# A change to a kernel

A Trainium2 kernel in raw Bass. Each change is traced through the code before it is run; then its result is given, and at the end why.

## The inputs

From the reference program:

~~~python
kernel_name = 'mk_adaln_d1_jaxref_r8_c5f8dd'
~~~

The reference program's inputs, by name, type and shape:

~~~text
L0_attn_x: float32 [8, 256, 128]
L0_attn_Wq: float32 [128, 64]
L0_attn_Wk: float32 [128, 64]
L0_attn_Wv: float32 [128, 64]
L0_attn_Wo: float32 [64, 128]
L0_attn_bo: float32 [128]
L0_attn_Wg: float32 [128, 1]
L0_attn_bg: float32 [1]
L0_attn_decay_param: float32 [1]
L0_ffn_gate_w: float32 [8, 128]
L0_ffn_shared_gate: float32 [256, 128]
L0_ffn_shared_up: float32 [256, 128]
L0_ffn_shared_down: float32 [128, 256]
L0_ffn_r_gate: float32 [8, 256, 128]
L0_ffn_r_up: float32 [8, 256, 128]
L0_ffn_r_down: float32 [8, 128, 256]
L0_c: float32 [8, 128]
L0_wmod: float32 [128, 768]
~~~

## The kernel

This version passes the check below. Parts that the changes do not touch are left out, as marked.

~~~python
from contextlib import ExitStack
import concourse.bass as bass
from concourse import mybir
F32 = mybir.dt.float32
BF16 = mybir.dt.bfloat16
I32 = mybir.dt.int32
ACT = mybir.ActivationFunctionType
ALU = mybir.AluOpType
AX_X = mybir.AxisListType.X
P = 128
B, L, D = 8, 256, 128
M = 64
F, E = 256, 8
FB = F // P
TPB = L // P
NT = B * TPB
NV = NT + E - 1
ROW = 2 * D + 1
G, TG = 4, NT // 4
BG = B // G
RING = 4
OG = -(-(NV + 4) // RING)
CHUNKS = [(0, 1), (1, 2), (2, 4), (4, 8), (8, 12), (12, 16)]
GATE_BANK, UP_BANK = (0, 2, 5), (1, 3, 4)
CHUNK_BANK = (4, 5, 6, 4, 5, 6)
EPS = 1e-5
DECAY_MIN, DECAY_MAX = 0.9, 0.999
ds = bass.ds
def adaln_block(nc, x, proj, row, c, modin, w_gu, w_down, out):
    sorted_rows = nc.dram_tensor("sorted_rows", (NT * P, ROW), F32).ap()
    gate_rows = nc.dram_tensor("gate_rows", (B, 2 * D), F32).ap()
    with ExitStack() as ctx:
        def sb(name, shape, dt=F32):
            return ctx.enter_context(nc.sbuf_tensor(name, shape, dt))
        def sem(name):
            return ctx.enter_context(nc.semaphore(name))
        bank = [ctx.enter_context(nc.psum_tensor(f"bank{i}", [P, 512], F32)) for i in range(8)]
        x_all = sb("x_all", [P, NT, D])
        projs = sb("projs", [M, 4 * D])
        rowb = sb("rowb", [P, D + 2])
        c_in = sb("c_in", [P, B])
        mods = sb("mods", [P, 6 * D + 1 + E])
        wgu = sb("wgu", [P, (E + 1) * 2 * F])
        wdn = sb("wdn", [P, (E + 1) * FB * D])
        c_t = c_in[:]
        wmod = mods[:, 0:6 * D]
        wg_col = mods[:, 6 * D:1 + 6 * D]
        gate_w = mods[:, 1 + 6 * D:1 + 6 * D + E]
        onef = sb("onef", [P, 2 * P])
        ident = sb("ident", [P, 2 * P])
# ... lines 51 to 57 left out
        before = sb("before", [P, NV])
# ... lines 59 to 62 left out
        first0 = sb("first0", [P, E * NT])
        mhalf = sb("mhalf", [P, NT])
        eps = sb("eps", [P, TPB])
        sigs = sb("sigs", [P, 9])
        warm = sb("warm", [P, 1])
        siluc = sb("siluc", [P, 8])
        decay = sb("decay", [P, 1])
        decay_pow = sb("decay_pow", [P, 3 * P])
        shsc = sb("shsc", [P, 4, B])
        gneg = sb("gneg", [B, 2 * D])
        gabs = sb("gabs", [B, 2 * D])
        gsign = sb("gsign", [B, 2 * D])
        grow = sb("grow", [B, 2 * D])
        gab = sb("gab", [P, B, 2 * D])
        ga_first = sb("ga_first", [P, 2, D])
        gabo = sb("gabo", [P, B, D])
        a_sb = sb("a_sb", [P, D])
        wvo = sb("wvo", [P, D])
        wvog = sb("wvog", [P, B * (D + 2)])
        st1 = sb("st1", [P, NT, 6])
        mv1 = sb("mv1", [P, NT, 2])
        ve1 = sb("ve1", [P, NT])
        rstd1 = sb("rstd1", [P, NT])
# ... lines 86 to 101 left out
        pay = sb("pay", [P, NT, ROW])
# ... lines 103 to 126 left out
        acts = [sb(f"acts{s}", [P, FB * 512]) for s in range(2)]
        shg = [sb(f"shg{s}", [P, 512]) for s in range(2)]
        rows = sb("rows", [P, NT, ROW])
        xs_all = sb("xs_all", [P, NT * P])
        routed = sb("routed", [P, NT * D])
        w_now = [sb(f"w_now{k}", [P, 2 * F]) for k in range(RING)]
        sge = [sb(f"sge{s}", [P, F]) for s in range(2)]
        acte = [sb(f"acte{s}", [P, F]) for s in range(2)]
        y = [sb(f"y{k}", [P, D]) for k in range(RING)]
        c_landed, row_in, mod_in, proj_in = sem("c_landed"), sem("row_in"), sem("mod_in"), sem("proj_in")
        x_in = [sem(f"x_in{i}") for i in range(4)]
        shared_in, routed_in = sem("shared_in"), sem("routed_in")
        scattered = sem("scattered")
        base_out = sem("base_out")
        rows_in = [sem(f"rows_in{n}") for n in range(len(CHUNKS))]
        added = [sem(f"added{k}") for k in range(RING)]
        const_step, const_ready = sem("const_step"), sem("const_ready")
        sig_ready, setup_step = sem("sig_ready"), sem("setup_step")
        silu_ready, mod_done, mod_ready = sem("silu_ready"), sem("mod_done"), sem("mod_ready")
        merge_done, merge_ready = sem("merge_done"), sem("merge_ready")
        grow_ready, ga_done, ga_ready = sem("grow_ready"), sem("ga_done"), sem("ga_ready")
        grow_out, gab_in = sem("grow_out"), sem("gab_in")
        wg_ready, wvog_ready, gabo_ready = sem("wg_ready"), sem("wvog_ready"), sem("gabo_ready")
        decay_ready = sem("decay_ready")
        stat1_ready, ve1_ready, rstd1_ready = sem("stat1_ready"), sem("ve1_ready"), sem("rstd1_ready")
        xn1_ready, t1_done, h_ready = sem("xn1_ready"), sem("t1_done"), sem("h_ready")
        q_done, q_ready, vo_done, vo_ready = sem("q_done"), sem("q_ready"), sem("vo_done"), sem("vo_ready")
        gate_step, gate2_step = sem("gate_step"), sem("gate2_step")
        s_done, p_ready, y_done = sem("s_done"), sem("p_ready"), sem("y_done")
        xb_ready, x1_ready, st2_step = sem("xb_ready"), sem("x1_ready"), sem("st2_step")
        mv2_ready, ve2_step, rstd2_ready = sem("mv2_ready"), sem("ve2_step"), sem("rstd2_ready")
        xn2_ready, t2_done, h2_ready = sem("xn2_ready"), sem("t2_done"), sem("h2_ready")
        logit_done, top_ready, score_ready = sem("logit_done"), sem("top_ready"), sem("score_ready")
        t3_done, xs_ready, gb_in = sem("t3_done"), sem("xs_ready"), sem("gb_in")
        route_step, hot_ready, rank_done = sem("route_step"), sem("hot_ready"), sem("rank_done")
        pos_ready, visits_ready = sem("pos_ready"), sem("visits_ready")
# ... lines 163 to 168 left out
        block = ctx.enter_context(nc.Block())
        x_tiles = x.rearrange("b (t p) d -> p (b t) d", p=P)
        out_tiles = out.rearrange("b (t p) d -> p (b t) d", p=P)
        out_rows = out.rearrange("b l d -> (b l) d")
        sorted_tiles = sorted_rows.rearrange("(j p) c -> p j c", p=P)
        SH = E * 2 * F
        SHD = E * FB * D
        @block.sync
        def _(sp):
            sp.dma_start(c_in[:], c).then_inc(c_landed, 16)
            sp.dma_start(mods[:], modin).then_inc(mod_in, 16)
            for i in range(4):
                sp.dma_start(x_all[:, 4 * i:4 * i + 4, :], x_tiles[:, 4 * i:4 * i + 4, :]).then_inc(x_in[i], 16)
            sp.dma_start(wgu[:, SH:], w_gu[:, SH:]).then_inc(shared_in, 16)
            sp.dma_start(wdn[:, SHD:], w_down[:, SHD:]).then_inc(shared_in, 16)
            sp.wait_ge(grow_ready, 1)
            sp.dma_start(gate_rows, grow[:]).then_inc(grow_out, 16)
            sp.wait_ge(grow_out, 16)
            sp.dma_start(gab[:].rearrange("p b d -> p (b d)"),
                         gate_rows.rearrange("b d -> (b d)").partition_broadcast(P)).then_inc(gab_in, 16)
            sp.dma_start(wgu[:, 0:SH], w_gu[:, 0:SH]).then_inc(routed_in, 16)
            sp.dma_start(wdn[:, 0:SHD], w_down[:, 0:SHD]).then_inc(routed_in, 16)
            sp.wait_ge(gab_in, 16)
            for t in range(TPB):
                sp.dma_start(pay[:, t:NT:TPB, D:2 * D], gab[:, :, D:2 * D]).then_inc(gb_in, 16)
            def base(g):
                sp.wait_ge(base_ready, g + 1)
                sp.dma_start(out_tiles[:, g * TG:(g + 1) * TG, :], x1[:, g * TG:(g + 1) * TG, :]).then_inc(base_out, 16)
            base(0)
            base(1)
            sp.wait_ge(scattered, 16 * NT)
            for n, (lo, hi) in enumerate(CHUNKS):
                sp.dma_start(rows[:, lo:hi, :], sorted_tiles[:, lo:hi, :]).then_inc(rows_in[n], 16)
            base(2)
            base(3)
            sp.wait_ge(base_out, 16 * G)
            for k in range(RING):
                sp.wait_ge(added[k], 16 * (NT // RING))
        @block.gpsimd
        def _(pool):
            nc.gpsimd.memset(onef[:], 1.0).then_inc(const_step, 1)
            pool.wait_ge(const_step, 1)
            nc.gpsimd.affine_select(out=ident[:], in_=onef[:], compare_op=ALU.is_equal, fill=0.0, base=0,
                                    pattern=[[-1, 2 * P]], channel_multiplier=1)
# ... lines 213 to 215 left out
            nc.gpsimd.memset(upto_self[:], -1.0).then_inc(const_step, 1)
            pool.wait_ge(const_step, 3)
            nc.gpsimd.affine_select(out=upto_self[:], in_=upto_self[:], compare_op=ALU.is_ge, fill=0.0, base=0,
                                    pattern=[[-1, P]], channel_multiplier=1)
            nc.gpsimd.iota(rev_i[:], pattern=[[-1, E]], base=E, channel_multiplier=0)
# ... lines 221 to 223 left out
            nc.gpsimd.iota(row_i[:], pattern=[[0, E - 1]], base=0, channel_multiplier=1)
            nc.gpsimd.iota(pay[:, :, 2 * D:ROW].bitcast(I32), pattern=[[P, NT]], base=0,
                           channel_multiplier=1)
            nc.gpsimd.memset(first0[:], 1.0).then_inc(const_step, 1)
            pool.wait_ge(const_step, 4)
            nc.gpsimd.tensor_copy(rev[:], rev_i[:])
            nc.gpsimd.tensor_copy(tile_end[:], tile_end_i[:])
# ... lines 231 to 238 left out
            def rstd_first(part, lo, hi):
                pool.wait_ge(stat1_ready, part + 1)
                nc.gpsimd.tensor_scalar(ve1[:, lo:hi], mv1[:, lo:hi, 1], EPS, None, ALU.add).then_inc(ve1_ready, 1)
                pool.wait_ge(ve1_ready, part + 1)
                nc.gpsimd.tensor_tensor(rstd1[:, lo:hi], ve1[:, lo:hi], mhalf[:, lo:hi], ALU.pow).then_inc(rstd1_ready, 1)
            wv = wvog[:].rearrange("p (b n) -> p b n", b=B)
            def weights(b):
                if b < 2:
                    pool.wait_ge(ga_ready, 1)
                    ga = ga_first[:, b, :]
                else:
                    pool.wait_ge(gab_in, 16)
                    ga = gab[:, b, 0:D]
                nc.gpsimd.tensor_tensor(wv[:, b, 0:D], ga, wvo[:], ALU.mult).then_inc(wvog_ready, 1)
            def residual(b):
                nc.gpsimd.tensor_tensor(gabo[:, b, :], gab[:, b, 0:D], rowb[:, 0:D], ALU.mult).then_inc(gabo_ready, 1)
                pool.wait_ge(gabo_ready, b + 1)
                nc.gpsimd.tensor_tensor(
                    xb[:, b * L:(b + 1) * L].rearrange("p (t d) -> p t d", t=TPB), x_all[:, b * TPB:(b + 1) * TPB, :],
                    gabo[:, b:b + 1, :].to_broadcast([P, TPB, D]), ALU.add).then_inc(xb_ready, 1)
            def rstd(b):
                s = b % 2
                pool.wait_ge(mv2_ready, b + 1)
                nc.gpsimd.tensor_tensor(ve2[s][:], mv2[s][:, :, 1], eps[:, 0:TPB], ALU.add).then_inc(ve2_step, 1)
                pool.wait_ge(ve2_step, b + 1)
                nc.gpsimd.tensor_tensor(rstd2[s][:], ve2[s][:], mhalf[:, 0:TPB], ALU.pow).then_inc(rstd2_ready, 1)
            rstd_first(0, 0, 4)
            pool.wait_ge(mod_in, 16)
            nc.gpsimd.tensor_copy(wv[:, :, D], wg_col.to_broadcast([P, B])).then_inc(wg_ready, 1)
            pool.wait_ge(merge_ready, 1)
            weights(0)
            weights(1)
            rstd_first(1, 4, 8)
            rstd_first(2, 8, NT)
            pool.wait_ge(row_in, 16)
            for i in range(4):
                pool.wait_ge(x_in[i], 16)
            weights(2)
            residual(0)
            residual(1)
            rstd(0)
            for b in range(1, B):
# ... lines 281 to 286 left out
                rstd(b)
            pool.wait_ge(pos_ready, 1)
            pool.wait_ge(gb_in, 16 * TPB)
            for t in range(NT):
                if t == 0:
                    pool.wait_ge(xs_ready, B - 1)
                if t == NT - TPB:
                    pool.wait_ge(xs_ready, B)
                nc.gpsimd.indirect_dma_start(sorted_rows, bass.IndirectOffsetOnAxis(pos[:, t:t + 1], 0),
                                             pay[:, t, :], None).then_inc(scattered, 16)
            pool.wait_ge(base_out, 16 * G)
            for t in range(NT):
                pool.wait_ge(y_ready, t + 1)
                nc.gpsimd.indirect_dma_start(out_rows, bass.IndirectOffsetOnAxis(rows[:, t, 2 * D:ROW].bitcast(I32), 0),
                                             y[t % RING][:], None, compute_op=ALU.add).then_inc(added[t % RING], 16)
        @block.scalar
        def _(act):
            act.wait_ge(const_step, 1)
            nc.scalar.activation(warm[:], onef[:, 0:1], ACT.Sigmoid)
            act.dma_start(rowb[:], row.partition_broadcast(P)).then_inc(row_in, 16)
            act.dma_start(projs[:], proj).then_inc(proj_in, 16)
            act.wait_ge(c_landed, 16)
            nc.scalar.activation(sigs[:, 0:8], c_t, ACT.Sigmoid).then_inc(sig_ready, 1)
            act.wait_ge(row_in, 16)
            nc.scalar.activation(sigs[:, 8:9], rowb[:, D + 1:D + 2], ACT.Sigmoid).then_inc(sig_ready, 1)
            act.wait_ge(merge_done, 1)
            nc.scalar.copy(a_sb[:], bank[3][:, 0:D])
            nc.scalar.copy(wvo[:], bank[3][:, D:2 * D]).then_inc(merge_ready, 1)
            def h_out(b):
                act.wait_ge(t1_done, b + 1)
                if b >= 2:
                    act.wait_ge(s_done, b - 1)
                    act.wait_ge(vo_done, b - 1)
                nc.scalar.activation(h_t[b % 2][:], bank[0][:, 0:L], ACT.Identity, bias=shsc[:, 0, b:b + 1],
                                     scale=shsc[:, 1, b:b + 1]).then_inc(h_ready, 1)
            def h2_out(b):
                act.wait_ge(t2_done, b + 1)
                nc.scalar.activation(h2_all[:, b * L:(b + 1) * L], bank[5][:, 0:L], ACT.Identity,
                                     bias=shsc[:, 2, b:b + 1], scale=shsc[:, 3, b:b + 1]).then_inc(h2_ready, 1)
            def gate_out(b):
                act.wait_ge(vo_done, b + 1)
                nc.scalar.activation(gate[b % 2][:], bank[2][:].rearrange("p (t n) -> p t n", t=TPB)[:, :, D],
                                     ACT.Sigmoid, bias=rowb[:, D:D + 1]).then_inc(gate_step, 1)
            def q_out(b):
                act.wait_ge(q_done, b + 1)
                nc.scalar.copy(q_t[b % 2][:], bank[1][:, 0:L]).then_inc(q_ready, 1)
            def gate2_out(b):
                act.wait_ge(gate_step, b + 1)
                nc.scalar.activation(gate2[b % 2][:], gate[b % 2][:], ACT.Square).then_inc(gate2_step, 1)
            def score_out(b):
                act.wait_ge(top_ready, b + 1)
                nc.scalar.activation(score[b % 2][:], top[:, b * TPB:(b + 1) * TPB], ACT.Sigmoid).then_inc(score_ready, 1)
            def vo_out(b):
                s = b % 2
                act.wait_ge(gate2_step, b + 1)
                if b >= 2:
                    act.wait_ge(y_done, b - 1)
                for t in range(TPB):
                    last = nc.scalar.mul(vo[s][:, t * D:(t + 1) * D], bank[2][:, t * 256:t * 256 + D],
                                         gate2[s][:, t:t + 1])
                last.then_inc(vo_ready, 1)
            def xs_out(b):
                act.wait_ge(score_ready, b + 1)
                act.wait_ge(t3_done, b + 1)
                for t in range(TPB):
                    last = nc.scalar.mul(pay[:, b * TPB + t, 0:D], bank[7][:, t * D:(t + 1) * D],
                                         score[b % 2][:, t:t + 1])
                last.then_inc(xs_ready, 1)
            act.wait_ge(mod_ready, 1)
            for b in range(B + 3):
                if b == 0:
# ... lines 358 to 373 left out
            def shared_silu(h):
                act.wait_ge(shgu_done, h + 1)
                if h >= FB:
                    act.wait_ge(shact_ready, h - 1)
                nc.scalar.activation(sg[h % FB][:], bank[GATE_BANK[h % 3]][:], ACT.Silu).then_inc(shsilu_ready, 1)
            for h in range(G * FB):
                shared_silu(h)
            def rows_t_out(n):
                lo, hi = CHUNKS[n]
                act.wait_ge(xr_done, n + 1)
                nc.scalar.copy(xs_all[:, lo * P:hi * P], bank[CHUNK_BANK[n]][:, 0:(hi - lo) * P]).then_inc(xr_ready, 1)
            def load_weights_at(g):
                _, values = nc.values_load_multi_w_load_instructions(
                    weights_at[0:1, ds(g * RING, RING)], engines=(mybir.EngineType.Activation,),
                    min_val=0, max_val=(E - 1) * 2 * F, skip_runtime_bounds_check_because="an expert's weights' start")
                return values
            def weights_out(v, s, start):
                if not isinstance(v, int) or v >= RING:
                    act.wait_ge(gu_done, v - RING + 1)
                nc.scalar.copy(w_now[s][:], wgu[:, ds(start, 2 * F)]).then_inc(w_ready, 1)
            def silu_out(v, s):
                act.wait_ge(gu_done, v + 1)
                if not isinstance(v, int) or v >= 2:
                    act.wait_ge(act_ready, v - 1)
                nc.scalar.activation(sge[s][:], bank[s][:, 0:F], ACT.Silu).then_inc(silu_e_ready, 1)
# ... lines 399 to 428 left out
        def _(dve):
            steps = [0]
            def chain(ins, signal=setup_step):
                steps[0] += 1
                ins.then_inc(signal, 1)
                dve.wait_ge(signal, steps[0])
            def stats1(lo, hi):
                for t in range(lo, hi):
                    if t % 4 == 0:
                        dve.wait_ge(x_in[t // 4], 16)
                    last = nc.vector.bn_stats(st1[:, t, :], x_all[:, t, :])
                chain(last)
                for t in range(lo, hi):
                    last = nc.vector.bn_aggr(mv1[:, t, :], st1[:, t, :])
                last.then_inc(stat1_ready, 1)
            logits = bank[6][:, 0:NT * E].rearrange("p (t e) -> p t e", t=NT)
            def choose(lo, hi):
                n = hi - lo
                if lo == 0:
                    dve.wait_ge(const_ready, 2)
                dve.wait_ge(top_ready, hi // TPB)
                chain(nc.vector.tensor_tensor(eq[:, lo:hi, :], logits[:, lo:hi, :],
                                              top[:, lo:hi].unsqueeze(2).to_broadcast([P, n, E]), ALU.is_equal))
                chain(nc.vector.tensor_tensor(cand[:, lo:hi, :], eq[:, lo:hi, :], rev[:].unsqueeze(1).to_broadcast([P, n, E]), ALU.mult))
                chain(nc.vector.tensor_reduce(best[:, lo:hi], cand[:, lo:hi, :], AX_X, ALU.max))
                nc.vector.tensor_tensor(one_hot[:, :, lo:hi].rearrange("p e t -> p t e"), cand[:, lo:hi, :],
                                        best[:, lo:hi].unsqueeze(2).to_broadcast([P, n, E]),
                                        ALU.is_equal).then_inc(hot_ready, 1)
            dve.wait_ge(sig_ready, 1)
            nc.vector.tensor_tensor(siluc[:], sigs[:, 0:8], c_t, ALU.mult).then_inc(silu_ready, 1)
            stats1(0, 4)
            dve.wait_ge(mod_done, 1)
            graw = bank[2][0:B, 0:2 * D]
            nc.vector.tensor_scalar(gsign[:], graw, 0.0, 0.5, ALU.is_ge, ALU.subtract)
            chain(nc.vector.tensor_scalar(gneg[:], graw, -2.0, None, ALU.mult))
            chain(nc.vector.scalar_tensor_tensor(out=gabs[:], in0=graw, scalar=2.0, in1=gneg[:], op0=ALU.mult,
                                                 op1=ALU.max))
            nc.vector.scalar_tensor_tensor(out=grow[:], in0=gabs[:], scalar=0.5, in1=gsign[:], op0=ALU.max,
                                           op1=ALU.mult).then_inc(grow_ready, 1)
            dve.wait_ge(mod_done, 2)
            mod_t = bank[1][:, 0:4 * B].rearrange("p (k b) -> p k b", k=4)
            nc.vector.tensor_copy(shsc[:, 0:4:2, :], mod_t[:, 0:4:2, :])
            nc.vector.tensor_scalar(shsc[:, 1:4:2, :], mod_t[:, 1:4:2, :], 1.0, None, ALU.add).then_inc(mod_ready, 1)
            def norm1(b):
                s = b % 2
                dve.wait_ge(rstd1_ready, min(b // 2 + 1, 3))
                if b >= 2:
                    dve.wait_ge(t1_done, b - 1)
                for t in range(TPB):
                    g = b * TPB + t
                    last = nc.vector.tensor_scalar(xn1[s][:, t * D:(t + 1) * D], x_all[:, g, :], mv1[:, g, 0:1],
                                                   rstd1[:, g:g + 1], ALU.subtract, ALU.mult)
                last.then_inc(xn1_ready, 1)
            def norm2(b):
                s = b % 2
                dve.wait_ge(rstd2_ready, b + 1)
                if b >= 2:
                    dve.wait_ge(t2_done, b - 1)
                for t in range(TPB):
                    last = nc.vector.tensor_scalar(xn2[s][:, t * D:(t + 1) * D], x1[:, b * TPB + t, :],
                                                   mv2[s][:, t, 0:1], rstd2[s][:, t:t + 1], ALU.subtract, ALU.mult)
                last.then_inc(xn2_ready, 1)
            def masked(b):
                dve.wait_ge(s_done, b + 1)
                if b >= 2:
                    dve.wait_ge(y_done, b - 1)
                nc.vector.tensor_tensor(p_t[b % 2][:], bank[3][:, 0:3 * P], decay_pow[:], ALU.mult).then_inc(p_ready, 1)
            def top_logit(b):
                dve.wait_ge(logit_done, b + 1)
                nc.vector.tensor_reduce(top[:, b * TPB:(b + 1) * TPB], bank[6][:, b * TPB * E:(b + 1) * TPB * E].rearrange(
                    "p (t e) -> p t e", t=TPB), AX_X, ALU.max).then_inc(top_ready, 1)
            def attended(b):
                s = b % 2
                dve.wait_ge(y_done, b + 1)
                dve.wait_ge(xb_ready, b + 1)
                nc.vector.tensor_tensor(x1[:, b * TPB:(b + 1) * TPB, :], bank[4][:, 0:L].rearrange("p (t d) -> p t d", t=TPB),
                                        xb[:, b * L:(b + 1) * L].rearrange("p (t d) -> p t d", t=TPB), ALU.add
                                        ).then_inc(x1_ready, 1)
            def stats2(b):
                s = b % 2
                dve.wait_ge(x1_ready, b + 1)
                for t in range(TPB):
                    last = nc.vector.bn_stats(st2[s][:, t, :], x1[:, b * TPB + t, :])
                last.then_inc(st2_step, 1)
            def moments2(b):
                s = b % 2
                dve.wait_ge(st2_step, b + 1)
                for t in range(TPB):
                    last = nc.vector.bn_aggr(mv2[s][:, t, :], st2[s][:, t, :])
                last.then_inc(mv2_ready, 1)
            norm1(0)
            norm1(1)
            dve.wait_ge(sig_ready, 2)
            chain(nc.vector.tensor_scalar(decay[:], sigs[:, 8:9], DECAY_MAX - DECAY_MIN, DECAY_MIN, ALU.mult, ALU.add))
            dve.wait_ge(const_ready, 1)
            chain(nc.vector.tensor_tensor_scan(decay_pow[:, 0:2 * P], decay[:].to_broadcast([P, 2 * P]), ident[:], 0.0,
                                               ALU.mult, ALU.add))
            chain(nc.vector.tensor_copy(decay_pow[:, 2 * P:3 * P], decay_pow[:, 0:P]))
            stats1(4, 8)
            stats1(8, NT)
            for b in range(1, B + 3):
# ... lines 530 to 554 left out
            with nc.allow_low_precision(reason="whole numbers below 2^24"):
                nc.vector.tensor_reduce(pos[:], place[:].rearrange("p e t -> p t e"), AX_X, ALU.add).then_inc(pos_ready, 1)
            def visits():
                chain(nc.vector.tensor_tensor(ended[:], ends[:, 0:E - 1].unsqueeze(1).to_broadcast([P, NT - 1, E - 1]),
                                              tile_end[:].unsqueeze(2).to_broadcast([P, NT - 1, E - 1]), ALU.is_le))
                chain(nc.vector.tensor_reduce(boundary[:], ended[:], AX_X, ALU.add))
                chain(nc.vector.tensor_tensor(boundary[:], boundary[:], tiles_f[:], ALU.add))
                chain(nc.vector.tensor_tensor(passed[:], boundary[:].unsqueeze(1).to_broadcast([P, NV, NT - 1]),
                                              before[:].unsqueeze(2).to_broadcast([P, NV, NT - 1]), ALU.is_le))
                chain(nc.vector.tensor_reduce(tile[:], passed[:], AX_X, ALU.add))
                nc.vector.scalar_tensor_tensor(out=expert[:, 4:NV + 4], in0=before[:], scalar=1.0, in1=tile[:],
                                               op0=ALU.add, op1=ALU.subtract)
                chain(nc.vector.tensor_scalar(tile_start[:, 2:NV + 2], tile[:], float(P), None, ALU.mult))
                nc.vector.tensor_copy(sum_at[:, 0:NV], tile_start[:, 2:NV + 2])
                nc.vector.tensor_scalar(weights_at[:], expert[:, 4:NV + 5], float(2 * F), None, ALU.mult)
                nc.vector.tensor_copy(offsets[:, :, 0, :], tile_start[:].rearrange("p (g k) -> p g k", k=RING))
                nc.vector.tensor_scalar(offsets[:, :, 1, :], expert[:].rearrange("p (g k) -> p g k", k=RING),
                                        float(FB * D), None, ALU.mult)
                chain(nc.vector.tensor_tensor(ends_row[:], ends[:, 0:E - 1], row_f[:], ALU.subtract))
                chain(nc.vector.tensor_tensor(behind[:], ends_row[:].unsqueeze(1).to_broadcast([P, NV, E - 1]),
                                              tile_start[:, 2:NV + 2].unsqueeze(2).to_broadcast([P, NV, E - 1]), ALU.is_le))
                chain(nc.vector.tensor_reduce(owner[:], behind[:], AX_X, ALU.add))
                nc.vector.tensor_tensor(mask[:], owner[:], expert[:, 4:NV + 4], ALU.is_equal).then_inc(visits_ready, 1)
            def shared_act(h):
                g = h // FB
                dve.wait_ge(shsilu_ready, h + 1)
                if g >= 2:
                    dve.wait_ge(shdown_done, g - 1)
                nc.vector.tensor_tensor(acts[g % 2][:, (h % FB) * 512:(h % FB + 1) * 512], bank[UP_BANK[h % 3]][:],
                                        sg[h % FB][:], ALU.mult).then_inc(shact_ready, 1)
            def shared_out(g):
                s = g % 2
                dve.wait_ge(shdown_done, g + 1)
                gb = gab[:, g * BG:(g + 1) * BG, D:2 * D]
                nc.vector.tensor_tensor(
                    shg[s][:].rearrange("p (b t d) -> p b t d", b=BG, t=TPB),
                    bank[6 + s][:].rearrange("p (b t d) -> p b t d", b=BG, t=TPB),
                    gb.unsqueeze(2).to_broadcast([P, BG, TPB, D]), ALU.mult).then_inc(shg_ready, 1)
                dve.wait_ge(shg_ready, g + 1)
                nc.vector.tensor_tensor(x1[:, g * TG:(g + 1) * TG, :], x1[:, g * TG:(g + 1) * TG, :],
                                        shg[s][:].rearrange("p (t d) -> p t d", t=TG), ALU.add).then_inc(base_ready, 1)
            dve.wait_ge(gab_in, 16)
            shared_act(0)
            shared_act(1)
            visits()
            for g in range(G):
                if g + 1 < G:
                    shared_act(2 * g + 2)
                shared_out(g)
                if g + 1 < G:
                    shared_act(2 * g + 3)
            def act_out(v, s):
                dve.wait_ge(silu_e_ready, v + 1)
                if not isinstance(v, int) or v >= 2:
                    dve.wait_ge(down_done, v - 1)
                nc.vector.tensor_tensor(acte[s][:], bank[s][:, F:2 * F], sge[s][:], ALU.mult).then_inc(act_ready, 1)
            def load_places(g):
                _, values = nc.values_load_multi_w_load_instructions(
                    sum_at[0:1, ds(g * RING, RING)], engines=(mybir.EngineType.DVE,),
                    min_val=0, max_val=(NT - 1) * D, skip_runtime_bounds_check_because="a tile's start")
                return values
            def sum_out(v, s, place):
                dve.wait_ge(down_done, v + 1)
                if not isinstance(v, int) or v >= 1:
                    dve.wait_ge(sum_ready, v)
                nc.vector.scalar_tensor_tensor(out=routed[:, ds(place, D)], in0=bank[2 + s][:, 0:D],
                                               scalar=mask[:, ds(v, 1)], in1=routed[:, ds(place, D)],
                                               op0=ALU.mult, op1=ALU.add).then_inc(sum_ready, 1)
            def y_out(t, k, wave):
                if wave is not None:
                    dve.wait_ge(added[k], 16 * wave)
                if isinstance(t, int) and t == 0:
                    for n in range(len(CHUNKS)):
                        dve.wait_ge(rows_in[n], 16)
                dve.wait_ge(sum_ready, t + E)
                nc.vector.tensor_tensor(y[k][:], routed[:, ds(t * D, D)],
                                        rows[:, ds(t, 1), D:2 * D].rearrange("p a d -> p (a d)"),
                                        ALU.mult).then_inc(y_ready, 1)
            FIRST = E + 1
            act_out(0, 0)
# ... lines 635 to 637 left out
            for v in range(2, 2 + 2 * RING):
                if (v - 2) % RING == 0:
                    sums = load_places((v - 2) // RING)
                act_out(v, v % 2)
                sum_out(v - 2, v % 2, sums[(v - 2) % RING])
                if v >= FIRST:
                    y_out(v - FIRST, (v - FIRST) % RING, None)
            for v in range(2 + 2 * RING, 2 + 3 * RING):
                if (v - 2) % RING == 0:
                    sums = load_places((v - 2) // RING)
                act_out(v, v % 2)
                sum_out(v - 2, v % 2, sums[(v - 2) % RING])
                y_out(v - FIRST, (v - FIRST) % RING, (v - FIRST) // RING or None)
            with dve.Fori(3, (NV - 2) // RING) as i:
                sums = load_places(i)
                for k in range(RING):
                    v = i * RING + (2 + k)
                    act_out(v, k % 2)
                    sum_out(v - 2, k % 2, sums[k])
                    y_out(i * RING + (2 + k - FIRST), (k + 1) % RING, i + (2 + k - FIRST) // RING)
            for v in range(2 + (NV - 2) // RING * RING, NV + 2):
                if v < NV:
                    act_out(v, v % 2)
                if (v - 2) % RING == 0:
                    sums = load_places((v - 2) // RING)
                sum_out(v - 2, v % 2, sums[(v - 2) % RING])
                y_out(v - FIRST, (v - FIRST) % RING, (v - FIRST) // RING)
        @block.tensor
        def _(pe):
            pe.wait_ge(mod_in, 16)
            pe.wait_ge(silu_ready, 1)
            nc.tensor.matmul(bank[2][0:B, 0:D], siluc[:], wmod[:, 2 * D:3 * D], start=True, stop=True)
            nc.tensor.matmul(bank[2][0:B, D:2 * D], siluc[:], wmod[:, 5 * D:6 * D], start=True, stop=True).then_inc(mod_done, 1)
            for n, k in enumerate((0, 1, 3, 4)):
                last = nc.tensor.matmul(bank[1][:, n * B:(n + 1) * B], wmod[:, k * D:(k + 1) * D], siluc[:], start=True, stop=True)
            last.then_inc(mod_done, 1)
            pe.wait_ge(proj_in, 16)
            nc.tensor.matmul(bank[3][:, 0:D], projs[:, 0:D], projs[:, D:2 * D], start=True, stop=True)
            nc.tensor.matmul(bank[3][:, D:2 * D], projs[:, 2 * D:3 * D], projs[:, 3 * D:4 * D], start=True,
                             stop=True).then_inc(merge_done, 1)
            def t1(b):
                pe.wait_ge(xn1_ready, b + 1)
                if b >= 1:
                    pe.wait_ge(h_ready, b)
                for t in range(TPB):
                    last = nc.tensor.transpose(bank[0][:, t * P:(t + 1) * P], xn1[b % 2][:, t * D:(t + 1) * D], ident[:, 0:P])
                last.then_inc(t1_done, 1)
            def project(b):
                s = b % 2
                pe.wait_ge(h_ready, b + 1)
                pe.wait_ge(wvog_ready, b + 1)
                if b >= 1:
                    pe.wait_ge(vo_ready, b)
                    pe.wait_ge(q_ready, b)
                for t in range(TPB):
                    last = nc.tensor.matmul(bank[2][:, t * 256:t * 256 + D + 1], h_t[s][:, t * P:(t + 1) * P],
                                            wvog[:, b * (D + 2):b * (D + 2) + D + 1], start=True, stop=True)
                last.then_inc(vo_done, 1)
                nc.tensor.matmul(bank[1][:, 0:L], a_sb[:], h_t[s][:], start=True, stop=True).then_inc(q_done, 1)
            def scores(b):
                s = b % 2
                pe.wait_ge(q_ready, b + 1)
                if b >= 1:
                    pe.wait_ge(p_ready, b)
                nc.tensor.matmul(bank[3][:, 0:L], h_t[s][:, 0:P], q_t[s][:], start=True, stop=True)
                nc.tensor.matmul(bank[3][:, L:L + P], h_t[s][:, P:L], q_t[s][:, P:L], start=True, stop=True).then_inc(s_done, 1)
            def attend(b):
                s = b % 2
                pe.wait_ge(p_ready, b + 1)
                pe.wait_ge(vo_ready, b + 1)
                if b >= 1:
                    pe.wait_ge(x1_ready, b)
                else:
                    pe.wait_ge(ga_ready, 1)
                nc.tensor.matmul(bank[4][:, 0:D], p_t[s][:, 0:P], vo[s][:, 0:D], start=True, stop=True)
                nc.tensor.matmul(bank[4][:, D:2 * D], p_t[s][:, P:2 * P], vo[s][:, 0:D], start=True, stop=False)
                nc.tensor.matmul(bank[4][:, D:2 * D], p_t[s][:, 2 * P:3 * P], vo[s][:, D:2 * D], start=False,
                                 stop=True).then_inc(y_done, 1)
            def t2(b):
                pe.wait_ge(xn2_ready, b + 1)
                if b >= 1:
                    pe.wait_ge(h2_ready, b)
                for t in range(TPB):
                    last = nc.tensor.transpose(bank[5][:, t * P:(t + 1) * P], xn2[b % 2][:, t * D:(t + 1) * D], ident[:, 0:P])
                last.then_inc(t2_done, 1)
# ... lines 723 to 739 left out
            def shared_up(h, u):
                g, f = h // FB, h % FB
                return nc.tensor.matmul(bank[(GATE_BANK, UP_BANK)[u][h % 3]][:],
                                        wgu[:, SH + u * F + f * P:SH + u * F + (f + 1) * P],
                                        h2_all[:, g * 512:(g + 1) * 512], start=True, stop=True)
            pe.wait_ge(grow_ready, 1)
            for b in range(2):
                last = nc.tensor.matmul(bank[4][:, b * D:(b + 1) * D], ident[0:B, b:b + 1].to_broadcast([B, P]),
# ... lines 748 to 775 left out
            nc.tensor.matmul(bank[4][:, 0:NT * E], upto_self[:], hot, start=True, stop=True)
            nc.tensor.matmul(bank[4][:, NT * E:2 * NT * E], oneb[:], hot, start=True, stop=True).then_inc(rank_done, 1)
            def shared_half(h):
                if h >= 3:
                    pe.wait_ge(shact_ready, h - 2)
                shared_up(h, 0)
                if h == 2:
                    pe.wait_ge(pos_ready, 1)
                shared_up(h, 1).then_inc(shgu_done, 1)
            def shared_down(g):
                pe.wait_ge(shact_ready, g * FB + FB)
                if g == 1:
                    pe.wait_ge(xs_ready, B)
                if g >= 2:
                    pe.wait_ge(base_ready, g - 1)
                for t in range(TG):
                    for f in range(FB):
                        last = nc.tensor.matmul(bank[6 + g % 2][:, t * D:(t + 1) * D],
                                                acts[g % 2][:, f * 512 + t * P:f * 512 + (t + 1) * P],
                                                wdn[:, SHD + f * D:SHD + (f + 1) * D], start=(f == 0), stop=(f == FB - 1))
                last.then_inc(shdown_done, 1)
# ... lines 797 to 804 left out
            def t_rows(n):
                lo, hi = CHUNKS[n]
                pe.wait_ge(rows_in[n], 16)
                if n == 2:
                    pe.wait_ge(base_ready, G)
                if n >= 3:
                    pe.wait_ge(xr_ready, n - 2)
                for t in range(lo, hi):
                    last = nc.tensor.transpose(bank[CHUNK_BANK[n]][:, (t - lo) * P:(t - lo + 1) * P], rows[:, t, 0:D],
                                               ident[:, 0:P])
                last.then_inc(xr_done, 1)
            def gate_up(v, s, k, chunks, start):
                pe.wait_ge(w_ready, v + 1)
                pe.wait_ge(xr_ready, chunks)
                if not isinstance(v, int) or v >= 2:
                    pe.wait_ge(act_ready, v - 1)
                for n in range(2 * FB):
                    last = nc.tensor.matmul(bank[s][:, n * P:(n + 1) * P], w_now[k][:, n * P:(n + 1) * P],
                                            xs_all[:, ds(start, P)], start=True, stop=True)
                last.then_inc(gu_done, 1)
            def down(v, s, start):
                pe.wait_ge(act_ready, v + 1)
                if not isinstance(v, int) or v >= 2:
                    pe.wait_ge(sum_ready, v - 1)
                for f in range(FB):
                    last = nc.tensor.matmul(bank[2 + s][:, 0:D], acte[s][:, f * P:(f + 1) * P],
                                            wdn[:, ds(start + f * D, D)], start=(f == 0), stop=(f == FB - 1))
                last.then_inc(down_done, 1)
            def load_offsets(g):
                _, values = nc.values_load_multi_w_load_instructions(
                    offsets[0:1, ds(g, 1), :, :].rearrange("p a u k -> p (a u k)"), engines=(mybir.EngineType.PE,),
                    min_val=0, max_val=(NT - 1) * P,
                    skip_runtime_bounds_check_because="a count of at most NT - 1 or E - 1 ends")
                return (values[0:RING], [v.with_bounds(min_val=0, max_val=(E - 1) * FB * D) for v in values[RING:2 * RING]])
# ... lines 839 to 862 left out
def kernel(**inputs):
    import numpy as np
    import concourse.bacc as bacc
    from concourse import mybir as mb
    from concourse.bass_utils import run_bass_kernel_spmd
    a = {k: np.asarray(v) for k, v in inputs.items()}
    at, ff = "L0_attn_", "L0_ffn_"
    gates = np.concatenate([a[ff + "r_gate"], a[ff + "shared_gate"][None]])
    ups = np.concatenate([a[ff + "r_up"], a[ff + "shared_up"][None]])
    downs = np.concatenate([a[ff + "r_down"], a[ff + "shared_down"][None]])
    arrays = {
        "x": a[at + "x"],
        "proj": np.concatenate([a[at + "Wq"].T, a[at + "Wk"].T, a[at + "Wv"].T, a[at + "Wo"]], axis=1),
        "row": np.concatenate([a[at + "bo"], a[at + "bg"], a[at + "decay_param"]]),
        "c": a["L0_c"].T,
        "modin": np.concatenate([a["L0_wmod"], a[at + "Wg"], a[ff + "gate_w"].T], axis=1),
        "w_gu": np.concatenate([gates, ups], axis=1).transpose(2, 0, 1).reshape(D, -1),
        "w_down": downs.transpose(0, 2, 1).reshape(E + 1, FB, P, D).transpose(2, 0, 1, 3).reshape(P, -1),
    }
    arrays = {k: np.ascontiguousarray(v) for k, v in arrays.items()}
    nc = bacc.Bacc("TRN2", target_bir_lowering=False, num_devices=1)
    args = [nc.dram_tensor(k, v.shape, mb.dt.from_np(v.dtype), kind="ExternalInput").ap() for k, v in arrays.items()]
    out = nc.dram_tensor("out", (B, L, D), F32, kind="ExternalOutput").ap()
    adaln_block(nc, *args, out)
    return run_bass_kernel_spmd(nc, [arrays], core_ids=[0]).results[0]["out"]
~~~

## The check

Each version is built for the chip and then run in the instruction-level simulator with its race detector on. The run must end, and the outputs must be finite and agree with the reference within bounds. A version can fail by a data race, a semaphore race, a deadlock, NaN or inf, wrong values, a read of memory that it has not written, or a refusal by the build. The simulator fills memory that was never written with NaN and refuses most reads of bytes that still belong to an earlier tile.

## Change 1, to the kernel above

~~~diff
--- before.py
+++ after.py
@@ -28,7 +28,7 @@
 ds = bass.ds
 def adaln_block(nc, x, proj, row, c, modin, w_gu, w_down, out):
     sorted_rows = nc.dram_tensor("sorted_rows", (NT * P, ROW), F32).ap()
-    gate_rows = nc.dram_tensor("gate_rows", (B, 2 * D), F32).ap()
+    gate_rows = nc.dram_tensor("gate_rows", (2, B, D), F32).ap()
     with ExitStack() as ctx:
         def sb(name, shape, dt=F32):
             return ctx.enter_context(nc.sbuf_tensor(name, shape, dt))
@@ -69,11 +69,12 @@
         decay = sb("decay", [P, 1])
         decay_pow = sb("decay_pow", [P, 3 * P])
         shsc = sb("shsc", [P, 4, B])
-        gneg = sb("gneg", [B, 2 * D])
-        gabs = sb("gabs", [B, 2 * D])
-        gsign = sb("gsign", [B, 2 * D])
+        gneg = sb("gneg", [B, D])
+        gabs = sb("gabs", [B, D])
+        gsign = sb("gsign", [B, D])
         grow = sb("grow", [B, 2 * D])
-        gab = sb("gab", [P, B, 2 * D])
+        ga_all = sb("ga_all", [P, B, D])
+        gb_all = sb("gb_all", [P, B, D])
         ga_first = sb("ga_first", [P, 2, D])
         gabo = sb("gabo", [P, B, D])
         a_sb = sb("a_sb", [P, D])
@@ -133,7 +134,8 @@
         sge = [sb(f"sge{s}", [P, F]) for s in range(2)]
         acte = [sb(f"acte{s}", [P, F]) for s in range(2)]
         y = [sb(f"y{k}", [P, D]) for k in range(RING)]
-        c_landed, row_in, mod_in, proj_in = sem("c_landed"), sem("row_in"), sem("mod_in"), sem("proj_in")
+        c_landed, row_in, proj_in = sem("c_landed"), sem("row_in"), sem("proj_in")
+        mod_gate_in, mod_in = sem("mod_gate_in"), sem("mod_in")
         x_in = [sem(f"x_in{i}") for i in range(4)]
         shared_in, routed_in = sem("shared_in"), sem("routed_in")
         scattered = sem("scattered")
@@ -145,7 +147,8 @@
         silu_ready, mod_done, mod_ready = sem("silu_ready"), sem("mod_done"), sem("mod_ready")
         merge_done, merge_ready = sem("merge_done"), sem("merge_ready")
         grow_ready, ga_done, ga_ready = sem("grow_ready"), sem("ga_done"), sem("ga_ready")
-        grow_out, gab_in = sem("grow_out"), sem("gab_in")
+        grow_out = [sem("ga_out"), sem("gb_out")]
+        gab_in = [sem("ga_in"), sem("gb_all_in")]
         wg_ready, wvog_ready, gabo_ready = sem("wg_ready"), sem("wvog_ready"), sem("gabo_ready")
         decay_ready = sem("decay_ready")
         stat1_ready, ve1_ready, rstd1_ready = sem("stat1_ready"), sem("ve1_ready"), sem("rstd1_ready")
@@ -176,21 +179,25 @@
         @block.sync
         def _(sp):
             sp.dma_start(c_in[:], c).then_inc(c_landed, 16)
-            sp.dma_start(mods[:], modin).then_inc(mod_in, 16)
-            for i in range(4):
+            sp.dma_start(mods[:, 0:2 * D], modin[:, 0:2 * D]).then_inc(mod_gate_in, 16)
+            sp.dma_start(x_all[:, 0:4, :], x_tiles[:, 0:4, :]).then_inc(x_in[0], 16)
+            sp.dma_start(mods[:, 2 * D:], modin[:, 2 * D:]).then_inc(mod_in, 16)
+            for i in range(1, 4):
                 sp.dma_start(x_all[:, 4 * i:4 * i + 4, :], x_tiles[:, 4 * i:4 * i + 4, :]).then_inc(x_in[i], 16)
             sp.dma_start(wgu[:, SH:], w_gu[:, SH:]).then_inc(shared_in, 16)
             sp.dma_start(wdn[:, SHD:], w_down[:, SHD:]).then_inc(shared_in, 16)
-            sp.wait_ge(grow_ready, 1)
-            sp.dma_start(gate_rows, grow[:]).then_inc(grow_out, 16)
-            sp.wait_ge(grow_out, 16)
-            sp.dma_start(gab[:].rearrange("p b d -> p (b d)"),
-                         gate_rows.rearrange("b d -> (b d)").partition_broadcast(P)).then_inc(gab_in, 16)
+            for h in range(2):
+                sp.wait_ge(grow_ready, h + 1)
+                sp.dma_start(gate_rows[h], grow[:, h * D:(h + 1) * D]).then_inc(grow_out[h], 16)
+            for h, full in ((0, ga_all), (1, gb_all)):
+                sp.wait_ge(grow_out[h], 16)
+                sp.dma_start(full[:].rearrange("p b d -> p (b d)"),
+                             gate_rows[h].rearrange("b d -> (b d)").partition_broadcast(P)).then_inc(gab_in[h], 16)
             sp.dma_start(wgu[:, 0:SH], w_gu[:, 0:SH]).then_inc(routed_in, 16)
             sp.dma_start(wdn[:, 0:SHD], w_down[:, 0:SHD]).then_inc(routed_in, 16)
-            sp.wait_ge(gab_in, 16)
+            sp.wait_ge(gab_in[1], 16)
             for t in range(TPB):
-                sp.dma_start(pay[:, t:NT:TPB, D:2 * D], gab[:, :, D:2 * D]).then_inc(gb_in, 16)
+                sp.dma_start(pay[:, t:NT:TPB, D:2 * D], gb_all[:]).then_inc(gb_in, 16)
             def base(g):
                 sp.wait_ge(base_ready, g + 1)
                 sp.dma_start(out_tiles[:, g * TG:(g + 1) * TG, :], x1[:, g * TG:(g + 1) * TG, :]).then_inc(base_out, 16)
@@ -247,11 +254,11 @@
                     pool.wait_ge(ga_ready, 1)
                     ga = ga_first[:, b, :]
                 else:
-                    pool.wait_ge(gab_in, 16)
-                    ga = gab[:, b, 0:D]
+                    pool.wait_ge(gab_in[0], 16)
+                    ga = ga_all[:, b, :]
                 nc.gpsimd.tensor_tensor(wv[:, b, 0:D], ga, wvo[:], ALU.mult).then_inc(wvog_ready, 1)
             def residual(b):
-                nc.gpsimd.tensor_tensor(gabo[:, b, :], gab[:, b, 0:D], rowb[:, 0:D], ALU.mult).then_inc(gabo_ready, 1)
+                nc.gpsimd.tensor_tensor(gabo[:, b, :], ga_all[:, b, :], rowb[:, 0:D], ALU.mult).then_inc(gabo_ready, 1)
                 pool.wait_ge(gabo_ready, b + 1)
                 nc.gpsimd.tensor_tensor(
                     xb[:, b * L:(b + 1) * L].rearrange("p (t d) -> p t d", t=TPB), x_all[:, b * TPB:(b + 1) * TPB, :],
@@ -457,18 +464,17 @@
             dve.wait_ge(sig_ready, 1)
             nc.vector.tensor_tensor(siluc[:], sigs[:, 0:8], c_t, ALU.mult).then_inc(silu_ready, 1)
             stats1(0, 4)
-            dve.wait_ge(mod_done, 1)
-            graw = bank[2][0:B, 0:2 * D]
-            nc.vector.tensor_scalar(gsign[:], graw, 0.0, 0.5, ALU.is_ge, ALU.subtract)
-            chain(nc.vector.tensor_scalar(gneg[:], graw, -2.0, None, ALU.mult))
-            chain(nc.vector.scalar_tensor_tensor(out=gabs[:], in0=graw, scalar=2.0, in1=gneg[:], op0=ALU.mult,
-                                                 op1=ALU.max))
-            nc.vector.scalar_tensor_tensor(out=grow[:], in0=gabs[:], scalar=0.5, in1=gsign[:], op0=ALU.max,
-                                           op1=ALU.mult).then_inc(grow_ready, 1)
-            dve.wait_ge(mod_done, 2)
-            mod_t = bank[1][:, 0:4 * B].rearrange("p (k b) -> p k b", k=4)
-            nc.vector.tensor_copy(shsc[:, 0:4:2, :], mod_t[:, 0:4:2, :])
-            nc.vector.tensor_scalar(shsc[:, 1:4:2, :], mod_t[:, 1:4:2, :], 1.0, None, ALU.add).then_inc(mod_ready, 1)
+            def gate_rows_out(h):
+                dve.wait_ge(mod_done, 1)
+                graw = bank[6][0:B, h * D:(h + 1) * D]
+                nc.vector.tensor_scalar(gsign[:], graw, 0.0, 0.5, ALU.is_ge, ALU.subtract)
+                chain(nc.vector.tensor_scalar(gneg[:], graw, -2.0, None, ALU.mult))
+                chain(nc.vector.scalar_tensor_tensor(out=gabs[:], in0=graw, scalar=2.0, in1=gneg[:], op0=ALU.mult,
+                                                     op1=ALU.max))
+                ins = nc.vector.scalar_tensor_tensor(out=grow[:, h * D:(h + 1) * D], in0=gabs[:], scalar=0.5,
+                                                     in1=gsign[:], op0=ALU.max, op1=ALU.mult)
+                ins.then_inc(grow_ready, 1)
+                return ins
             def norm1(b):
                 s = b % 2
                 dve.wait_ge(rstd1_ready, min(b // 2 + 1, 3))
@@ -516,7 +522,14 @@
                 for t in range(TPB):
                     last = nc.vector.bn_aggr(mv2[s][:, t, :], st2[s][:, t, :])
                 last.then_inc(mv2_ready, 1)
+            gate_rows_out(0)
             norm1(0)
+            dve.wait_ge(mod_done, 2)
+            mod_t = bank[1][:, 0:4 * B].rearrange("p (k b) -> p k b", k=4)
+            nc.vector.tensor_copy(shsc[:, 0:4:2, :], mod_t[:, 0:4:2, :])
+            nc.vector.tensor_scalar(shsc[:, 1:4:2, :], mod_t[:, 1:4:2, :], 1.0, None, ALU.add).then_inc(mod_ready, 1)
+            dve.wait_ge(grow_ready, 1)
+            gate_rows_out(1)
             norm1(1)
             dve.wait_ge(sig_ready, 2)
             chain(nc.vector.tensor_scalar(decay[:], sigs[:, 8:9], DECAY_MAX - DECAY_MIN, DECAY_MIN, ALU.mult, ALU.add))
@@ -585,7 +598,7 @@
             def shared_out(g):
                 s = g % 2
                 dve.wait_ge(shdown_done, g + 1)
-                gb = gab[:, g * BG:(g + 1) * BG, D:2 * D]
+                gb = gb_all[:, g * BG:(g + 1) * BG, :]
                 nc.vector.tensor_tensor(
                     shg[s][:].rearrange("p (b t d) -> p b t d", b=BG, t=TPB),
                     bank[6 + s][:].rearrange("p (b t d) -> p b t d", b=BG, t=TPB),
@@ -593,7 +606,7 @@
                 dve.wait_ge(shg_ready, g + 1)
                 nc.vector.tensor_tensor(x1[:, g * TG:(g + 1) * TG, :], x1[:, g * TG:(g + 1) * TG, :],
                                         shg[s][:].rearrange("p (t d) -> p t d", t=TG), ALU.add).then_inc(base_ready, 1)
-            dve.wait_ge(gab_in, 16)
+            dve.wait_ge(gab_in[1], 16)
             shared_act(0)
             shared_act(1)
             visits()
@@ -649,10 +662,11 @@
                 sum_out(v - 2, v % 2, sums[(v - 2) % RING])
                 y_out(v - FIRST, (v - FIRST) % RING, (v - FIRST) // RING or None)
             with dve.Fori(3, (NV - 2) // RING) as i:
-                sums = load_places(i)
                 for k in range(RING):
                     v = i * RING + (2 + k)
                     act_out(v, k % 2)
+                    if k == 0:
+                        sums = load_places(i)
                     sum_out(v - 2, k % 2, sums[k])
                     y_out(i * RING + (2 + k - FIRST), (k + 1) % RING, i + (2 + k - FIRST) // RING)
             for v in range(2 + (NV - 2) // RING * RING, NV + 2):
@@ -664,12 +678,13 @@
                 y_out(v - FIRST, (v - FIRST) % RING, (v - FIRST) // RING)
         @block.tensor
         def _(pe):
+            pe.wait_ge(mod_gate_in, 16)
+            pe.wait_ge(silu_ready, 1)
+            nc.tensor.matmul(bank[6][0:B, 0:2 * D], siluc[:], wmod[:, 0:2 * D], start=True, stop=True).then_inc(mod_done, 1)
             pe.wait_ge(mod_in, 16)
-            pe.wait_ge(silu_ready, 1)
-            nc.tensor.matmul(bank[2][0:B, 0:D], siluc[:], wmod[:, 2 * D:3 * D], start=True, stop=True)
-            nc.tensor.matmul(bank[2][0:B, D:2 * D], siluc[:], wmod[:, 5 * D:6 * D], start=True, stop=True).then_inc(mod_done, 1)
-            for n, k in enumerate((0, 1, 3, 4)):
-                last = nc.tensor.matmul(bank[1][:, n * B:(n + 1) * B], wmod[:, k * D:(k + 1) * D], siluc[:], start=True, stop=True)
+            for n in range(4):
+                last = nc.tensor.matmul(bank[1][:, n * B:(n + 1) * B], wmod[:, (2 + n) * D:(3 + n) * D], siluc[:],
+                                        start=True, stop=True)
             last.then_inc(mod_done, 1)
             pe.wait_ge(proj_in, 16)
             nc.tensor.matmul(bank[3][:, 0:D], projs[:, 0:D], projs[:, D:2 * D], start=True, stop=True)
@@ -870,12 +885,13 @@
     gates = np.concatenate([a[ff + "r_gate"], a[ff + "shared_gate"][None]])
     ups = np.concatenate([a[ff + "r_up"], a[ff + "shared_up"][None]])
     downs = np.concatenate([a[ff + "r_down"], a[ff + "shared_down"][None]])
+    wmod = a["L0_wmod"]
     arrays = {
         "x": a[at + "x"],
         "proj": np.concatenate([a[at + "Wq"].T, a[at + "Wk"].T, a[at + "Wv"].T, a[at + "Wo"]], axis=1),
         "row": np.concatenate([a[at + "bo"], a[at + "bg"], a[at + "decay_param"]]),
         "c": a["L0_c"].T,
-        "modin": np.concatenate([a["L0_wmod"], a[at + "Wg"], a[ff + "gate_w"].T], axis=1),
+        "modin": np.concatenate([wmod[:, k * D:(k + 1) * D] for k in (2, 5, 0, 1, 3, 4)] + [ a[at + "Wg"], a[ff + "gate_w"].T], axis=1),
         "w_gu": np.concatenate([gates, ups], axis=1).transpose(2, 0, 1).reshape(D, -1),
         "w_down": downs.transpose(0, 2, 1).reshape(E + 1, FB, P, D).transpose(2, 0, 1, 3).reshape(P, -1),
     }
~~~

### Trace

1. The diff, in order.
- `gate_rows` becomes (2, B, D).
- `gneg`, `gabs`, `gsign` shrink to [B, D]; `gab` splits into `ga_all` and `gb_all`, [P, B, D] each.
- Semaphores: `mod_gate_in` is new; `grow_out` and `gab_in` become lists of two.
- SP: `modin` loads in two column ranges around the first x load; the gate rows go out and come back per half; `pay` takes `gb_all`.
- Pool: `weights` and `residual` read `ga_all`.
- DVE: `gate_rows_out(h)` reads bank 6; the `shsc` step moves behind `norm1(0)`; `shared_out` reads `gb_all`; `load_places(i)` moves behind the first `act_out` in the Fori.
- PE: one 256-column gate matmul into bank 6, four modulation matmuls shifted to blocks 2 to 5.
- Host: `wmod` columns reordered (2, 5, 0, 1, 3, 4).

2. Column order. Host block 0 is old 2 and block 1 is old 5, so `wmod[:, 0:2 * D]` gives old 2 in output columns 0:128 and old 5 in 128:256, as the two old matmuls did. For n = 0, 1, 2, 3 the blocks read are 2, 3, 4, 5, which are old 0, 1, 3, 4. `mod_t` therefore keeps its k order. `wg_col` at 768 and `gate_w` at 769:777 stay put, since the six blocks still total 768 columns.

3. Are the mods bytes present before they are read? The gate matmul reads columns 0:256 after `pe.wait_ge(mod_gate_in, 16)`. The others read 256:768 after `pe.wait_ge(mod_in, 16)`, and Pool's `wg_col` copy has its own `mod_in` wait. Each semaphore belongs to one DMA of 16, and the Trainium skill's DMA page says the full 16 means all data landed. Columns 0:256 and 256:777 cover the tensor. `x_in[0]` and then i = 1, 2, 3 cover all 16 x tiles once.

4. The gate matmul's legality: `siluc` [128, 8] stationary gives 8 output partitions; the moving operand is [128, 256] fp32; 1 KiB of bank 6 is written. The PSUM page's limit is one bank of 512 fp32 per matmul, so this fits.

5. Does bank 6 meet another user? Printed users are the logits (read by `top_logit` and `choose`), `bank[6 + s]` in the shared phase, and `CHUNK_BANK`. Batch 0's logits need `h2_ready`, which needs `t2_done`, then `xn2_ready` from `norm2(0)`. That stands after `gate_rows_out(1)` on the DVE. Its three PSUM readers are the gsign, gneg and gabs ops; the last two are chained with waits, and the final `grow` op uses SBUF only. The gsign op has no increment, but the skill describes the VectorE queue as strict FIFO, and the later chained DVE completions follow it. The logit matmul itself is left out; by its data it cannot precede h2. Between mod_done 1 and 2 the PE writes bank 1 and then bank 3 while the DVE reads bank 6, so banks differ.

6. Bank 1: `mod_t` is read after `mod_done` 2. PE overwrites bank 1 in `project(0)`, after `h_ready` 1, which ACT raises after `act.wait_ge(mod_ready, 1)`. `mod_ready` is raised by the second reader. Bank 2 no longer has an early DVE reader.

7. Can the second gate call overwrite scratch that the first still reads? The last op of call 0 reads `gabs` and `gsign` and raises `grow_ready` to 1. Before call 1 stands `dve.wait_ge(grow_ready, 1)`. `gneg` was read by call 0's gabs op, which `chain` already waited for. Inside each call `gsign` precedes two chained steps before its reader. This reuse is ordered.

8. Chain counts. `stats1(0, 4)` uses step 1, call 0 uses 2 and 3, call 1 uses 4 and 5, the decay steps go on from 6. `steps[0]` advances when the call is traced, so program order and counter agree; only the DVE raises `setup_step` in the printed lines. `mod_done` passes 1 then 2 in PE order, and the repeated wait for 1 in call 1 is satisfied already. `grow_ready` reaches 1, then 2, with the DVE waiting between.

9. Early release at `grow_ready` 1: PE builds the first gates while the DVE writes `grow[:, D:2 * D]`. The rhs is on a left-out line, but each output `bank[4][:, b * D:(b + 1) * D]` is D columns and fills `ga_first`, the ga half. Under that use it reads columns 0:128, which are complete. SP's first DMA reads the same half, so writes and reads stay disjoint.

10. DRAM round trip. Half h: `wait_ge(grow_ready, h + 1)`, store of [8, 128] into `gate_rows[h]`, own semaphore `grow_out[h]` to 16, then a broadcast of 1024 values into [128, 1024] and own `gab_in[h]`. The first store is not separately awaited before the second, but they target different halves and semaphores. Values land as b * D + d, matching [P, B, D].

11. Consumers. `weights(2)` waits `gab_in[0]` before `residual(0)` reads `ga_all`; later Pool reads follow. `pay` receives [128, 8, 128] from `gb_all` after `gab_in[1]`, with the destination stepping 2 over 16 tiles: 8 entries. `shared_out(0)` reads batches 0:2 of `gb_all` and `shared_out(3)` reads 6:8, after the DVE's `gab_in[1]` wait. Left-out Pool lines may contain further calls, which go through the same helpers.

12. Deadlock question: SP now needs `grow_ready` 2, which needs `norm1(0)` and `mod_done` 2. `norm1(0)` waits `rstd1_ready` 1; Pool's `rstd_first(0, 0, 4)` needs only `stat1_ready` 1, raised earlier on the DVE, and it stands before Pool's mod, merge and ga waits. `mod_done` 2 needs DMAs issued before SP's wait. ACT waits `mod_ready`, but nothing before it on the DVE needs ACT beyond `sig_ready` 1, given earlier. No cycle closes.

13. The Fori. For k = 0 `act_out(v, 0)` uses no `sums`; then `load_places(i)` loads four values before the first `sum_out`. At i = 3 the slice starts at 12; the loop's last trip is i = 4 with NV = 23, start 16. `sum_at` was filled in `visits`, followed by chained DVE steps. k = 1 to 3 use the same list.

14. Space shrinks: two 4 KiB halves replace 8 KiB, and scratch is halved. Three semaphores are added.

15. Forecast: a pass. The riskiest new access is call 1 rewriting `gsign` and `gabs`, closed by `dve.wait_ge(grow_ready, 1)`; next is the bank 6 reuse, closed by the chain through `xn2_ready`. The remaining doubt lies in the unprinted gate broadcast and logit lines.

Verdict before the run: it passes the check (chance of passing: 90 in 100).

### Result

The version passed the check.

## Why change 1 passed

A near version failed with a data race:

~~~text
PsumBankConflict: PSUM bank conflict (core 0): PE WRITE(bank2) and the earlier DVE READ(bank2) both use PSUM bank 2, partitions 0-31, and nothing orders them: the earlier instruction is DVE instruction #20 and engine PE is only synchronized with DVE instructions through #17.
[cut]
~~~

From that version to this one:

~~~diff
--- before.py
+++ after.py
@@ -467,5 +467,5 @@
             def gate_rows_out(h):
                 dve.wait_ge(mod_done, 1)
-                graw = bank[2][0:B, h * D:(h + 1) * D]
+                graw = bank[6][0:B, h * D:(h + 1) * D]
                 nc.vector.tensor_scalar(gsign[:], graw, 0.0, 0.5, ALU.is_ge, ALU.subtract)
                 chain(nc.vector.tensor_scalar(gneg[:], graw, -2.0, None, ALU.mult))
@@ -681,5 +681,5 @@
             pe.wait_ge(mod_gate_in, 16)
             pe.wait_ge(silu_ready, 1)
-            nc.tensor.matmul(bank[2][0:B, 0:2 * D], siluc[:], wmod[:, 0:2 * D], start=True, stop=True).then_inc(mod_done, 1)
+            nc.tensor.matmul(bank[6][0:B, 0:2 * D], siluc[:], wmod[:, 0:2 * D], start=True, stop=True).then_inc(mod_done, 1)
             pe.wait_ge(mod_in, 16)
             for n in range(4):
~~~

The early-read gates are the weak place. `gate_rows_out(1)` now stands after the op that raises `mod_ready`, so its PSUM reads run late. ACT's `h_out(0)` follows `mod_ready`, and PE's `project(0)` follows `h_ready`; no wait there covers the second gate half.

In the near version the gates lay in bank 2, which `project(0)` writes. Counting printed DVE compute ops from 1, #17 is the `shsc` op with `mod_ready` and #20 is the gabs op of `gate_rows_out(1)`. That matches the message: PE is synchronized through #17 only. The PE write is likely the first matmul of `project(0)`, since the message does not name it.

Here `graw = bank[6][0:B, h * D:(h + 1) * D]` and the gate matmul into `bank[6]` keep those reads apart. The next printed data-dependent user, the logits, needs h2, hence `xn2_ready` from `norm2(0)`, which is issued on DVE after the chained reads. The logit matmul itself is not printed.

The deciding rule is the message's: two engines on one bank and the same 32 partitions need an order. The PSUM page agrees, per bank and quadrant. In the kernel before the change, all gate reads preceded `mod_ready`, which protected bank 2.

The trace in hindsight. The forecast was right. Step 5 decided it, by the path through `xn2_ready`; step 6 noted that bank 2 lost its early DVE reader, without saying that `project(0)` would collide with it. One step is false: step 5, "Between mod_done 1 and 2 the PE writes bank 1 and then bank 3"; the bank 3 matmuls come after the second `mod_done` increment, so only bank 1 is written between. The banks still differ. Recounted and sound: chain steps 2 to 5, NV = 23, the last Fori trip 4 with start 16, and three added semaphores. Steps 5, 9 and 11 lean on left-out lines: the logit matmul, the gate broadcast's rhs and further Pool calls. The simulator pass settles those for the checker; the chip is not run.

To carry over. When PSUM reads are moved behind a signal that used to follow them, check which later matmul writes that bank on the strength of that signal, and whether another wait orders the moved reads before it.
